# Graph diffusion, gated experts, edge tensor products and grouped sparse feed-forward

A Trainium2 kernel in raw Bass, and a series of changes to it. Each change is traced through the code, then its result is given.

The kernel normalises 256 rows of 512 features, applies a three-step graph diffusion and a gated feed-forward layer, forms products of gathered node segments and edge segments along NP paths, and ends in a grouped sparse feed-forward layer. The 34 edge tiles run in blocks of 10, 14 and 10, and each path selects 32-column segments by numbers unpacked from words held in registers. In the first two blocks, some products are made wholly by the vector engine, while the others, and all of the last block, are first scaled by the scalar engine; both go through 12 rotating slots. The tensor engine sums the kept tiles in PSUM, the vector engine adds the rest in SBUF, and one-hot matmuls scatter both back to the nodes. Explicit semaphores such as `scaled`, `mults`, `psums`, `sums` and `row_in` order the engines and DMAs.

## The inputs

The reference program's inputs, by name, type and shape:

~~~text
x: float32 [256, 512]
src: int32 [4352]
dst: int32 [4352]
edge_attr_512: float32 [4352, 512]
L0_gnn_W: float32 [512, 512]
L0_gnn_b: float32 [512]
L0_gnn_diffusion_weights: float32 [4]
L0_ffn_Wr: float32 [512, 4]
L0_ffn_br: float32 [4]
L0_ffn_Wgate: float32 [4, 512, 4]
L0_ffn_bgate: float32 [4, 4]
L0_ffn_W1: float32 [16, 512, 64]
L0_ffn_W3: float32 [16, 512, 64]
L0_ffn_W2: float32 [16, 64, 512]
L1_gnn_path_coeffs: float32 [64]
L1_gnn_path_indices: int32 [64, 3]
L1_ffn_controller: float32 [512, 16, 4]
L1_ffn_f1: float32 [512, 16, 4, 32]
L1_ffn_f2: float32 [16, 4, 32, 512]
~~~

## The kernel

This version passes the check below. Parts that the changes do not touch are left out, as marked.

~~~python
import concourse.bass as bass
from concourse import mybir
from contextlib import ExitStack
def graph_and_experts(nc, x, src, dst, edge, gnn_w, gnn_b, diff_w, wr, br, wgate, bgate,
                      w1, w3, w2, coef, paths, ctrl, f1, f2, out):
    F32, BF16, I32 = mybir.dt.float32, mybir.dt.bfloat16, mybir.dt.int32
    ALU, ACT, AX = mybir.AluOpType, mybir.ActivationFunctionType, mybir.AxisListType
    P = 128
    N, D = x.shape
    H = N // P
    KC = D // P
    E = src.shape[0]
    T = E // P
    NP = coef.shape[0]
    U = 32
    NS = D // U
    G = wr.shape[1]
    EX = wgate.shape[1]
    HC = w2.shape[0] // P
    STEPS = diff_w.shape[0] - 1
    TG = 16
    NG = N // TG
    ES = ctrl.shape[1]
    FC = f2.shape[0] // P
    EQ = ES // FC
    FE = P // EQ
    PH = P // TG
    ROWQ = 4
    RQ = P // ROWQ
    EQX = EX // ROWQ
    QF = FC // EQ
    GR = 32 // TG
    NR = P // 32
    BLOCKS = [10, 14, 10]
    FIRST = [0, 10, 24]
    KEPT = [8, 6, 4]
    PT = 4
    PE_TILES = 7
    EARLY_CLEAR = 4
    PT2 = [k - PT for k in KEPT]
    ROW_PATHS = -(-NP // 3)
    COL_PATHS = -(-NP // 6)
    assert NS ** 6 <= 2 ** 24
    LEAD, REST_LEAD = 6, 11
    NB = len(BLOCKS)
    QT = -(-PE_TILES // 4)
    BMAX = max(BLOCKS)
    LATE = FIRST[2]
    SLOTS = 12
    OWN_SLOTS, XN_SLOTS, PART_SLOTS = 5, 2, 3
    DR = 5
    BEHIND = 14
    DIRECT = [16, 16, 0]
    SPLIT = 5
    OH_A, OH_B = 5, 9
    assert sum(BLOCKS) == T and STEPS == 3
    with ExitStack() as ctx:
        def sb(name, shape, dt=F32):
            return ctx.enter_context(nc.sbuf_tensor(name, shape, dt))
        def sem(name):
            return ctx.enter_context(nc.semaphore(name))
        psum = ctx.enter_context(nc.psum_tensor("psum", [P, 8 * 512], F32))
        bank = [psum[:, i * 512:(i + 1) * 512] for i in range(8)]
        def path_sums(k):
            return psum[:, bass.ds(k * PT + 4 * 512, PT * U)]
        def more_sums(b, k):
            return psum[:, bass.ds(k * PT2[b], PT2[b] * U)]
        xs = sb("xs", [P, H, D])
        xn = sb("xn", [P, H, D])
        edges = sb("edges", [P, T, D])
        src_t = sb("src_t", [P, H, PE_TILES * P], BF16)
        xn_rows = nc.dram_tensor("xn_rows", [N, D], F32, kind="Internal").ap()
        big = sb("big", [P, (2 * BLOCKS[0] + BLOCKS[1] + BLOCKS[1] - KEPT[1]) * D + T * N // 2 + 2 * T + 3 * NP])
# ... lines 74 to 89 left out
        def extra_slots(room, n):
            return room[:, 0:n * BMAX * U].rearrange("p (s t u) -> p s t u", s=n, u=U)
# ... lines 92 to 96 left out
        def slot(n):
            return slots[n % SLOTS]
        def direct(b, p):
            return p < DIRECT[b]
        def carve(base, dt_size=4):
# ... lines 102 to 185 left out
        def load_words(engine, lo, n):
            regs = [engine.alloc_register(f"{engine.engine.name}_word{load_words.made + i}") for i in range(n)]
            load_words.made += n
            engine.load(regs, path_w[0:1, lo:lo + n])
            return [engine.snap(r, donate=True, min_val=0, max_val=NS ** 6 - 1) for r in regs]
        load_words.made = 0
        def moved(engine, value, top):
            reg = engine.alloc_register(f"{engine.engine.name}_moved{load_words.made}")
            load_words.made += 1
            engine.reg_mov(reg, value)
            return engine.snap(reg, donate=True, min_val=0, max_val=top)
        def move_word(engine, words, i):
            words[i] = moved(engine, words[i], NS ** 6 - 1)
        def column(word, field):
            v = word
            if field:
                v = v // NS ** field
            if field < 5:
                v = v % NS
            return nc.s_assert_within(v * U, 0, (NS - 1) * U,
                                      skip_runtime_bounds_check_because="segment numbers are below the segments")
        def first_column(words, p):
            return column(words[p % ROW_PATHS], 2 * (p // ROW_PATHS))
        def out_column(words, p):
            return column(words[p % ROW_PATHS], 2 * (p // ROW_PATHS) + 1)
        def single_column(words, p):
            return column(words[p // 6], p % 6)
        def scatter_order(b):
            tiles = [FIRST[b] + i % BLOCKS[b] for i in range(KEPT[b], KEPT[b] + BLOCKS[b])]
            return [(FIRST[b] + i, t) for i, t in enumerate(tiles)]
        def tile_sums(b, t):
            i = t - FIRST[b]
            return kept_sums[b][:, i, :] if i < KEPT[b] else rest_sums[b][:, i - KEPT[b], :]
        def scatter_paths(b):
            n = BLOCKS[b - 1] if b else 0
            return [1 + i * (NP - 4) // n for i in range(n)]
        scatter_tile = {n: t for b in range(NB) for n, t in scatter_order(b)}
        split_tiles = [t for _, t in scatter_order(NB - 1)][BLOCKS[NB - 1] - SPLIT:]
        def gather_bank(t):
            return bank[(0, 1, 2, 4, 5, 6, 7, 3)[t % 8]]
        def copied_before(t):
            return (t + 1) // 2
        def sum_banks(b):
            return [4, 5, 6, 7] + list(range(PT2[b]))
        def banks_before(b):
            return sum(len(sum_banks(i)) for i in range(b))
        def rows_bank(q, h):
            return bank[(6, 7, 0, 1, 2, 3, 4, 5)[H * q + h]]
        def f2_sb(c):
            return f2_lo[:, c, :] if c < 6 else f2_hi[:, c - 6, :]
# ... lines 236 to 274 left out
        def halves(ap):
            return ap.rearrange("(h p) f -> p h f", p=P)
        def rows(ap):
            return ap.rearrange("(c p) n -> p c n", p=P)
        edge_v = edge.rearrange("(p t) f -> p t f", p=P)
        @block.sync
        def _(sp):
# ... lines 282 to 312 left out
            for i in range(0, 6, 2):
                sp.wait_ge(mults, NP * (NB - 1) + 44 + 3 * i)
                sp.dma_start(f2_lo[:, i:i + 2, :], rows(f2)[:, i:i + 2, :]).then_inc(f2_in, 16)
            sp.wait_ge(mults, NP * NB)
            sp.dma_start(f2_hi, rows(f2)[:, 6:FC, :]).then_inc(f2b_in, 16)
            for h in range(H):
# ... lines 319 to 322 left out
        def _(pool):
            def eye_of(ap, base, made_at):
                pool.wait_ge(made, made_at)
                return nc.gpsimd.affine_select(out=ap, in_=ap, compare_op=ALU.not_equal, fill=1.0, base=base,
                                               pattern=[[-1, ap.shape[-1]]], channel_multiplier=1)
            nc.gpsimd.memset(ident[:], 0.0).then_inc(made, 1)
            nc.gpsimd.memset(ident_b, 0.0).then_inc(made, 1)
            nc.gpsimd.memset(eye, 0.0).then_inc(made, 1)
            nc.gpsimd.memset(zero_b[:], 0.0).then_inc(const, 1)
            nc.gpsimd.iota(iota_b[:], pattern=[[1, N]], base=0, channel_multiplier=0,
                           allow_small_or_imprecise_dtypes=True).then_inc(const, 1)
            nc.gpsimd.iota(node_id[:], pattern=[[P, H]], base=0, channel_multiplier=1,
                           allow_small_or_imprecise_dtypes=True).then_inc(const, 1)
            nc.gpsimd.memset(eps[:], 1e-5).then_inc(const, 1)
            eye_of(ident[:], 0, 1).then_inc(const, 1)
            eye_of(ident_b, 0, 2).then_inc(const, 1)
            for h in range(H):
                eye_of(eye[:, h, :], P * h, 3).then_inc(const, 1)
            pool.wait_ge(xn_ready, 2 * H)
            nc.gpsimd.memset(spread, 0.0).then_inc(made, 1)
            for j in range(ROWQ):
                pool.wait_ge(made, 4 + j)
                nc.gpsimd.affine_select(out=spread, in_=spread, compare_op=ALU.not_equal, fill=1.0, base=-j * (RQ + EQX),
                                        pattern=[[-1, EQX], [0, HC * P // EX]], channel_multiplier=1)\
                    .then_inc(sel_ready if j == ROWQ - 1 else made, 1)
            def gather_rows(b):
                if b == 0:
                    pool.wait_ge(xn_out, 16 * H)
                if b >= 2:
                    pool.wait_ge(mults, NP * (b - 1))
                for i in range(0 if b else PE_TILES, BLOCKS[b]):
                    nc.gpsimd.indirect_dma_start(
                        out=x1g[b % 2][:, i, :], out_offset=None, in_=xn_rows,
                        in_offset=bass.IndirectOffsetOnAxis(ap=idx_i[:, 0, FIRST[b] + i:FIRST[b] + i + 1], axis=0))\
                        .then_inc(row_in[b], 16)
            pool.wait_ge(cnt_ps, 1)
            nc.gpsimd.memset(rest_sums[0], 0.0).then_inc(cleared[0], 1)
            nc.gpsimd.memset(rest_sums[1][:, EARLY_CLEAR:, :], 0.0).then_inc(cleared[1], 1)
            gather_rows(0)
            gather_rows(1)
            gather_rows(2)
            pool.wait_ge(sums, NP * NB)
            pool.wait_ge(mults, NP * NB)
            nc.gpsimd.memset(select, 0.0).then_inc(made, 1)
            nc.gpsimd.iota(tie.rearrange("p (g t) -> p g t", t=TG), pattern=[[0, PH], [1, TG]], base=0,
                           channel_multiplier=0, allow_small_or_imprecise_dtypes=True).then_inc(sel_ready, 1)
            se_v = select.rearrange("k (c g e) -> k c g e", g=PH, e=EQ)
            for h in range(H):
                pool.wait_ge(made, 8 + h)
                nc.gpsimd.affine_select(out=se_v, in_=se_v, compare_op=ALU.not_equal, fill=1.0, base=-ES * h,
                                        pattern=[[-EQ, FC], [0, PH], [-1, EQ]], channel_multiplier=1)\
                    .then_inc(sel_ready if h else made, 1)
        @block.scalar
        def _(act):
            def root_of_variance(n, h):
                act.wait_ge(var_ready, H * n + h + 1)
                nc.scalar.activation(root[:, h:h + 1], mv[:, h, 1:2], ACT.Sqrt, bias=eps[:]).then_inc(root_ready, 1)
            def copy_xnT(stage, to):
                act.wait_ge(xnT_ps, 2 * stage + 1)
                nc.scalar.activation(to[:, 0:2, :].rearrange("p c n -> p (c n)"), bank[0], ACT.Copy)\
                    .then_inc(xnT_ready, 1)
            act.wait_ge(const, 4)
            def copy_broadcast(lo, hi):
                for q in range(lo, hi):
                    n = min(4, PE_TILES - 4 * q) * P
                    act.wait_ge(bc_ps, q + 1)
                    nc.scalar.activation(src_bc[:, q * 512:q * 512 + n], bank[6 + q % 2][:, 0:n], ACT.Copy)\
                        .then_inc(bc_copied, 1)
# ... lines 391 to 418 left out
            def copy_gathered(t):
                act.wait_ge(gat_ps, t + 1)
                nc.scalar.activation(x1g[0][:, t, :], gather_bank(t), ACT.Copy).then_inc(gathered, 1)
            def one_hot(n):
                if n >= DR:
                    act.wait_ge(scattered, n - DR + 1)
                nc.scalar.activation(dst_oh[:, n % DR, :], dst_ohb[:, scatter_tile[n], :], ACT.Copy).then_inc(dst_made, 1)
            def scattered_at(n):
                b = max(i for i in range(NB) if FIRST[i] <= n)
                return NP * (b + 1) + scatter_paths(b + 1)[n - FIRST[b]]
            words = []
            def scale(n):
# ... lines 431 to 434 left out
                if p == DIRECT[b]:
                    act.wait_ge(edge_in[b], 16 if b < NB - 1 else 16 * (BLOCKS[b] // 2))
                if b and (p % 6 == 0 or p == DIRECT[b]):
                    move_word(act, words, p // 6)
                act.wait_ge(psums, n + 1 - SLOTS)
                act.wait_ge(sums, n + 1 - SLOTS)
                nc.scalar.activation(slot(n)[:, 0:BLOCKS[b], :],
                                     edges[:, FIRST[b]:FIRST[b] + BLOCKS[b], bass.ds(single_column(words, p), U)],
                                     ACT.Copy, scale=coef_b[:, p:p + 1]).then_inc(scaled, 1)
            def copy_sums(b, lo, hi):
                if b >= 2:
                    act.wait_ge(scattered, FIRST[b - 1])
                for i, q in enumerate(sum_banks(b)[lo:hi], lo):
                    act.wait_ge(block_ps, banks_before(b) + i + 1)
                    if i < PT:
                        nc.scalar.activation(
                            kept_sums[b][:, 0:PT, i * P:(i + 1) * P].rearrange("p t (k u) -> p k t u", u=U),
                            bank[q].rearrange("p (k t u) -> p k t u", t=PT, u=U), ACT.Copy).then_inc(block_out, 1)
                    else:
                        w = D // PT2[b]
                        nc.scalar.activation(
                            kept_sums[b][:, PT:KEPT[b], (i - PT) * w:(i - PT + 1) * w].rearrange("p t (k u) -> p k t u", u=U),
                            bank[q].rearrange("p (k t u) -> p k t u", t=PT2[b], u=U), ACT.Copy).then_inc(block_out, 1)
            act.wait_ge(small_in, 16 * 5)
            act.wait_ge(onehot, 2 * T)
            for n in range(DR):
                one_hot(n)
            for t in range(0, PE_TILES, 2):
                copy_gathered(t)
            for n in range(NP * NB):
                b, p = n // NP, n % NP
                if b == 1 and p == 0:
                    copy_sums(0, 0, 8)
                if b == 2 and p == 0:
                    act.wait_ge(scattered, FIRST[1])
                    for i in range(BLOCKS[b] - KEPT[b]):
                        nc.scalar.activation(rest_sums[b][:, i, :], zero_b[:, 0:1].broadcast_to([P, D]), ACT.Copy)\
                            .then_inc(cleared[b], 1)
                for m in range(DR, T - SPLIT):
                    if scattered_at(m - DR) + BEHIND == n:
# ... lines 475 to 509 left out
        def _(dve):
            links = [0]
            lns = [0]
            def link(ins):
                links[0] += 1
                ins.then_inc(chain, 1)
                dve.wait_ge(chain, links[0])
            def variance(h):
                link(nc.vector.bn_stats(out=stats[:, h, :], in_=xs[:, h, :]))
                nc.vector.bn_aggr(out=mv[:, h, :], in_=stats[:, h, :]).then_inc(var_ready, 1)
            def normalise(h):
                lns[0] += 1
                dve.wait_ge(root_ready, lns[0])
                link(nc.vector.reciprocal(rstd[:, h:h + 1], root[:, h:h + 1]))
                nc.vector.tensor_scalar(xn[:, h, :], xs[:, h, :], mv[:, h, 0:1], rstd[:, h:h + 1],
                                        ALU.subtract, ALU.mult).then_inc(xn_ready, 1)
            def copy_xnT(stage, to):
                dve.wait_ge(xnT_ps, 2 * stage + 2)
                nc.vector.tensor_copy(to[:, 2:4, :].rearrange("p c n -> p (c n)"), bank[1]).then_inc(xnT_ready, 1)
            def one_hots(lo, hi):
                for t in range(lo, hi):
                    nc.vector.tensor_scalar(src_oh[:, t, :], iota_b[:], idx_f[:, 0, t:t + 1], None, ALU.is_equal)\
                        .then_inc(onehot, 1)
                    nc.vector.tensor_scalar(dst_ohb[:, t, :], iota_b[:], idx_f[:, 1, t:t + 1], None, ALU.is_equal)\
                        .then_inc(onehot, 1)
# ... lines 535 to 551 left out
            def src_one_hots(lo, hi):
                for q in range(lo, hi):
                    n = min(4, PE_TILES - 4 * q) * P
                    dve.wait_ge(bc_copied, q + 1)
                    for h in range(H):
                        nc.vector.tensor_scalar(src_t[:, h, q * 512:q * 512 + n], src_bc[:, q * 512:q * 512 + n],
                                                node_id[:, h:h + 1], None, ALU.is_equal).then_inc(src_made, 1)
# ... lines 559 to 569 left out
            for h in range(H):
                nc.vector.tensor_scalar(cmat[:, h, :], adj[:, h, :], rinv[:, h, :], None, ALU.mult).then_inc(cmat_ready, 1)
            link(nc.vector.tensor_scalar(series2, adj, dw_b[:, 2:3], None, ALU.mult))
            dve.wait_ge(h_ps, 1)
# ... lines 574 to 576 left out
            for h in range(H):
                nc.vector.scalar_tensor_tensor(out=series2[:, h, :], in0=bank[1][:, h * N:(h + 1) * N], scalar=dw_b[:, 3:4],
                                               in1=series2[:, h, :], op0=ALU.mult, op1=ALU.add).then_inc(series2_ready, 1)
            nc.vector.tensor_scalar(series, adj, dw_b[:, 1:2], None, ALU.mult).then_inc(chain, 1)
            nc.vector.tensor_scalar(w0sum, rsum, dw_b[:, 0:1], None, ALU.mult).then_inc(chain, 1)
            links[0] += 2
            dve.wait_ge(chain, links[0])
            for h in range(H):
                link(nc.vector.scalar_tensor_tensor(out=series[:, h, :], in0=eye[:, h, :], scalar=w0sum[:, h, :],
                                                    in1=series[:, h, :], op0=ALU.mult, op1=ALU.add))
            dve.wait_ge(h_ps, 2)
            nc.vector.tensor_tensor(cur[:, 1, :], bank[3], bias_b, ALU.add).then_inc(h_ready, 1)
            dve.wait_ge(s3_ps, 1)
            for h in range(H):
                nc.vector.tensor_tensor(series[:, h, :], series[:, h, :], bank[4][:, h * N:(h + 1) * N], ALU.add)\
                    .then_inc(series_ready, 1)
            for h in range(H):
                dve.wait_ge(relu_done, h + 1)
                link(nc.vector.tensor_tensor(xs[:, h, :], xs[:, h, :], xn[:, h, :], ALU.add))
# ... lines 596 to 600 left out
            R = H * (1 + G)
            sm = [0]
            def room(n):
                v = small[:, sm[0]:sm[0] + n]
                sm[0] += n
                return v
# ... lines 607 to 619 left out
            def pairs():
                return room(R * G * G).rearrange("p (r i j) -> p r i j", i=G, j=G)
# ... lines 622 to 657 left out
            def pack_paths():
                def part(lo, n):
                    return path_w[:, lo:lo + n].rearrange("o (n k) -> o n k", k=1)
                dve.wait_ge(path_in, 16)
                for field in range(1, 6):
                    for at, count, every in ((0, ROW_PATHS, 2), (ROW_PATHS, COL_PATHS, 1), (ROW_PATHS + COL_PATHS, COL_PATHS, 1)):
# ... lines 664 to 670 left out
                        last = nc.vector.scalar_tensor_tensor(
                            out=part(at, n), in0=path_i[:, more.start:more.stop:more.step, k:k + 1], scalar=float(NS ** field),
                            in1=part(at, n) if field > 1 else path_i[:, first.start:first.stop:first.step, k0:k0 + 1],
                            op0=ALU.mult, op1=ALU.add)
                        last.then_inc(packed if field == 5 else chain, 1)
                    if field < 5:
                        links[0] += 3
                        dve.wait_ge(chain, links[0])
            def hidden(c):
                dve.wait_ge(gated, c + 1)
                nc.vector.tensor_tensor(hT[:, c, :], gate[c % 2], bank[2 + c % 4][:, N:2 * N], ALU.mult).then_inc(hid, 1)
            for c in range(HC):
                if c == 2:
# ... lines 684 to 689 left out
                for j in {5: (0, 1, 2), 7: (3,)}.get(c, ()):
                    dve.wait_ge(tw_ps, j + 1)
                    dve.wait_ge(hid, 2 * j + 2)
                    v = hT[:, 2 * j:2 * j + 2, :].rearrange("p c n -> p (c n)")
                    nc.vector.tensor_tensor(v, v, bank[(0, 1, 6, 7)[j]], ALU.mult).then_inc(hid_w, 1)
            for h in range(H):
                dve.wait_ge(down_ps, h + 1)
                nc.vector.tensor_tensor(xs[:, h, :], xs[:, h, :], bank[2 + h], ALU.add).then_inc(x2_ready, 1)
                dve.wait_ge(x2_ready, h + 1)
                variance(h)
                normalise(h)
                for k in range(2):
                    dve.wait_ge(part_a, 2 * h + k + 1)
                    dve.wait_ge(xn_ready, 2 * H + h + 1)
                    if k:
                        dve.wait_ge(part_r, 2 * h + 1)
                    nc.vector.tensor_tensor((rest, xparts[:, 2])[k][:, h, :], (xn, rest)[k][:, h, :], xparts[:, k, h, :], ALU.subtract)\
                        .then_inc(part_r, 1)
            nc.vector.memset(rest_sums[1][:, 0:EARLY_CLEAR, :], 0.0).then_inc(cleared[1], 1)
            dve.wait_ge(packed, 3)
            words = [load_words(dve, 0, ROW_PATHS + -(-DIRECT[0] // 6))]
            for t in range(1, PE_TILES, 2):
                dve.wait_ge(gat_ps, t + 1)
                nc.vector.tensor_copy(x1g[0][:, t, :], gather_bank(t)).then_inc(gathered_odd, 1)
            dve.wait_ge(gathered_odd, PE_TILES // 2)
            words += [[None] * len(words[0]) for _ in range(1, NB)]
            def product_columns(n):
                b, p = divmod(n, NP)
                if b and p < ROW_PATHS:
                    words[b][p] = moved(dve, words[b - 1][p], NS ** 6 - 1)
                cols = [first_column(words[b], p)]
                if direct(b, p):
                    if b and p % 6 == 0:
                        words[b][ROW_PATHS + p // 6] = moved(dve, words[b - 1][ROW_PATHS + p // 6], NS ** 6 - 1)
                    cols.append(single_column(words[b][ROW_PATHS:], p))
                return [moved(dve, c, (NS - 1) * U) for c in cols]
            def multiply(n, cols):
                b, p = divmod(n, NP)
                tiles, xg = BLOCKS[b], x1g[b % 2]
                if p == 0:
                    if b == 0:
                        dve.wait_ge(gathered, copied_before(PE_TILES))
                        dve.wait_ge(xn_out, 16 * H)
                    dve.wait_ge(row_in[b], 16 * (tiles if b else tiles - PE_TILES))
                    if DIRECT[b]:
                        dve.wait_ge(edge_in[b], 16)
                v = slot(n)[:, 0:tiles, :]
                if direct(b, p):
                    if n >= SLOTS:
                        dve.wait_ge(psums, n + 1 - SLOTS)
                    nc.vector.scalar_tensor_tensor(
                        out=v, in0=xg[:, 0:tiles, bass.ds(cols[0], U)], scalar=coef_b[:, p:p + 1],
                        in1=edges[:, FIRST[b]:FIRST[b] + tiles, bass.ds(cols[1], U)], op0=ALU.mult, op1=ALU.mult).then_inc(mults, 1)
                    return
                dve.wait_ge(scaled, sum(not direct(*divmod(m, NP)) for m in range(n + 1)))
                nc.vector.tensor_tensor(v, xg[:, 0:tiles, bass.ds(cols[0], U)], v, ALU.mult).then_inc(mults, 1)
            def add(n):
                b, p = divmod(n, NP)
                if p == 0:
                    dve.wait_ge(mults, n + 1)
                    dve.wait_ge(cleared[b], b + 1 if b < NB - 1 else BLOCKS[b] - KEPT[b])
                if n:
                    dve.wait_ge(sums, n)
                v = rest_sums[b][:, :, bass.ds(out_column(words[b], p), U)]
                nc.vector.tensor_tensor(v, v, slot(n)[:, KEPT[b]:BLOCKS[b], :], ALU.add).then_inc(sums, 1)
            multiply(0, product_columns(0))
            cols = product_columns(1)
            for n in range(NP * NB):
                if n + 1 < NP * NB:
                    multiply(n + 1, cols)
                if n + 2 < NP * NB:
                    cols = product_columns(n + 2)
                add(n)
            for i in range(SPLIT + 1):
                if i < SPLIT:
                    v = tile_sums(NB - 1, split_tiles[i])
                    dve.wait_ge(hi_done, i + 1)
                    nc.vector.tensor_tensor(v, v, sum_parts[:, i, 0, :], ALU.subtract).then_inc(left_done, 1)
                if i:
                    dve.wait_ge(mid_done, i)
                    nc.vector.tensor_tensor(sum_parts[:, i - 1, 2, :], tile_sums(NB - 1, split_tiles[i - 1]),
                                            sum_parts[:, i - 1, 1, :], ALU.subtract).then_inc(lo_done, 1)
            dve.wait_ge(mults, NP * NB)
            def fold(to, of, k):
                return nc.vector.tensor_reduce(to.rearrange("p (e o) -> p e o", o=1), of.rearrange("p (a e) -> p e a", e=k), AX.X,
                                               ALU.add)
            def count_runs(to, of, k):
                return nc.vector.tensor_reduce(to.rearrange("p (e o) -> p e o", o=1), of.rearrange("p (e a) -> p e a", e=k), AX.X,
                                               ALU.add)
# ... lines 779 to 783 left out
            nc.vector.tensor_copy(set_wide.rearrange("p (e f) -> p e f", f=FE),
                                  set_of.rearrange("p (e o) -> p e o", o=1).broadcast_to([P, EQ, FE])).then_inc(row_masks, 1)
            nc.vector.tensor_copy(group_wide.rearrange("p (g t) -> p g t", t=TG),
                                  row_group.rearrange("p (g o) -> p g o", o=1).broadcast_to([P, PH, TG])).then_inc(row_masks, 1)
            for h in range(H):
                dve.wait_ge(half_done, h + 1)
                nc.vector.tensor_tensor(xs[:, h, :], xs[:, h, :], bank[2 + h], ALU.add).then_inc(x3_ready, 1)
                if h:
                    normalise(h - 1)
                dve.wait_ge(x3_ready, h + 1)
                variance(h)
            normalise(H - 1)
            copy_xnT(2, xnT2)
            dve.wait_ge(sel_ready, 3)
            dve.wait_ge(lg_ps, 1)
            link(nc.vector.scalar_tensor_tensor(out=logit, in0=tie, scalar=1e-6 / (TG - 1), in1=bank[4][:, 0:P],
                                                op0=ALU.mult, op1=ALU.add))
            lg = logit.rearrange("p (g t) -> p g t", t=TG)
            tp = top.rearrange("p (g o) -> p g o", o=1)
            link(nc.vector.tensor_reduce(tp, lg, AX.X, ALU.max))
            nc.vector.tensor_tensor(permT.rearrange("p (g t) -> p g t", t=TG), lg, tp.broadcast_to([P, PH, TG]), ALU.is_equal)\
                .then_inc(perm_ready, 1)
# ... lines 806 to 813 left out
            for i in range(1, H * NR, 2):
                dve.wait_ge(y_ps, i + 1)
                nc.vector.tensor_copy(yT[:, :, :, 8 * i:8 * i + 8].rearrange("p k c n -> p (k c) n"),
                                      bank[i].rearrange("p (a n) -> p a n", n=GR * EQ)).then_inc(y_odd, 1)
            for h in range(H):
                dve.wait_ge(pf_ps, h + 1)
                nc.vector.tensor_tensor(
                    back[:, h], bank[h].rearrange("p (a n) -> p a n", n=P),
                    group_wide.rearrange("p (a n) -> p a n", a=1).broadcast_to([P, QF, P]), ALU.mult).then_inc(back_ready, 1)
            for k in range(2):
                dve.wait_ge(in_ps, k + 1)
                nc.vector.scalar_tensor_tensor(
                    out=hid_x[:, k], in0=bank[2 + k].rearrange("p (a n) -> p a n", n=P), scalar=0.0,
                    in1=set_wide.rearrange("p (a n) -> p a n", a=1).broadcast_to([P, EQ, P]),
                    op0=ALU.max, op1=ALU.mult).then_inc(hid_made, 1)
            for q in range(QF):
                dve.wait_ge(rows_ps, H * q + 2)
# ... lines 831 to 835 left out
        def _(pe):
            mm = nc.tensor.matmul
            def keep_warm(to, n):
                for _ in range(n):
                    mm(to[:, 0:N], zero_b[:], iota_b[:], start=True, stop=True)
            def transpose_xn(stage):
                for h in range(H):
                    if stage:
                        keep_warm(bank[5], ((34, 6), (18, 12))[stage - 1][h])
                    pe.wait_ge(xn_ready, H * (stage if stage < 2 else 3) + h + 1)
                    for kc in range(KC):
                        last = nc.tensor.transpose(bank[kc // 2][:, (kc % 2) * N + h * P:(kc % 2) * N + (h + 1) * P],
                                                   xn[:, h, kc * P:(kc + 1) * P], ident[:])
                        if h == H - 1 and kc % 2 == 1:
                            last.then_inc(xnT_ps, 1)
                if stage:
                    keep_warm(bank[5], 8)
                pe.wait_ge(xnT_ready, 2 * (stage + 1))
            pe.wait_ge(const, 4 + 2 + H)
            pe.wait_ge(idx_ready, 2)
            def broadcast(q):
                if q >= 2:
                    pe.wait_ge(bc_copied, q - 1)
                for t in range(4 * q, min(4 * q + 4, PE_TILES)):
                    last = mm(bank[6 + q % 2][:, (t % 4) * P:(t % 4 + 1) * P], src_b[:, t:t + 1].broadcast_to([P, P]),
                              ident_b, start=True, stop=True)
                last.then_inc(bc_ps, 1)
            def count(lo, hi):
                for t in range(lo, hi):
                    pe.wait_ge(onehot, 2 * (t + 1))
                    for h in range(H):
                        last = mm(bank[4 + h][:, 0:N], src_oh[:, t, h * P:(h + 1) * P], dst_ohb[:, t, :],
                                  start=t == 0, stop=t == T - 1)
                if hi == T:
                    last.then_inc(cnt_ps, 1)
            for q in range(QT):
                if q == QT - 1:
                    keep_warm(bank[3], 16)
                broadcast(q)
            count(0, OH_B)
            transpose_xn(0)
            pe.wait_ge(w_in, 16)
            def project(h, lo, hi):
                for kc in range(lo, hi):
                    last = mm(bank[2 + h], xnT[:, kc, h * P:(h + 1) * P], w_sb[:, kc, :], start=kc == 0, stop=kc == KC - 1)
                if hi == KC:
                    last.then_inc(h_ps, 1)
            def square(to, left, right, done, ready):
                for h in range(H):
                    for c in range(H):
                        pe.wait_ge(ready, c + 1)
                        last = mm(to[:, h * N:(h + 1) * N], left[:, c, h * P:(h + 1) * P], right[:, c, :],
                                  start=c == 0, stop=c == H - 1)
                last.then_inc(done, 1)
# ... lines 890 to 903 left out
            pe.wait_ge(h_ready, H)
            pe.wait_ge(bc_copied, QT)
            for h in range(H):
                for c in range(H):
# ... lines 908 to 943 left out
            for h in range(H):
# ... lines 945 to 948 left out
                last.then_inc(down_ps, 1)
            def gather_part(t, h, k):
                last = mm(gather_bank(t), src_t[:, h, t * P:(t + 1) * P], xparts[:, k, h, :],
                          start=h == 0 and k == 0, stop=h == H - 1 and k == 2)
                if h == H - 1 and k == 2:
                    last.then_inc(gat_ps, 1)
            def scatter(b, n, t):
                if n == FIRST[b]:
                    pe.wait_ge(sums, NP * (b + 1))
                if t == FIRST[b] or n == 0:
                    pe.wait_ge(block_out, banks_before(b + 1))
                pe.wait_ge(dst_made, n + 1)
                for h in range(H):
                    last = mm(bank[2 + h], dst_oh[:, n % DR, h * P:(h + 1) * P], tile_sums(b, t), start=n == 0, stop=False)
                last.then_inc(scattered, 1)
            def scatter_split(i):
                pe.wait_ge(lo_done, i + 1)
                for h in range(H):
                    for k in range(3):
                        last = mm(bank[2 + h], dst_ohb[:, split_tiles[i], h * P:(h + 1) * P], sum_parts[:, i, k, :],
                                  start=False, stop=i == SPLIT - 1 and k == 2)
                    if i == SPLIT - 1:
                        last.then_inc(half_done, 1)
            pe.wait_ge(src_made, 2 * QT)
            pe.wait_ge(part_a, 2)
            pe.wait_ge(part_r, 2)
            pe.wait_ge(x2_ready, 1)
            for t in range(PE_TILES):
                for k in range(3):
                    gather_part(t, 0, k)
            for k in range(3):
                pe.wait_ge((part_a, part_a, part_r)[k], (3, 4, 4)[k])
                for t in range(PE_TILES):
                    gather_part(t, 1, k)
            pe.wait_ge(packed, 3)
            words = load_words(pe, ROW_PATHS + COL_PATHS, COL_PATHS)
            for b in range(NB):
                scatters = scatter_order(b - 1) if b else []
                scatter_at = scatter_paths(b)
                if b == 0:
                    pe.wait_ge(x2_ready, H)
                    pe.wait_ge(gathered, copied_before(PE_TILES))
                    pe.wait_ge(gathered_odd, PE_TILES // 2)
                for i, q in enumerate(sum_banks(b)):
                    if b:
                        pe.wait_ge(block_out, banks_before(b - 1) + i + 1)
                    mm(bank[q], zero_b[:], dst_ohb[:, 0:2, :].rearrange("p t n -> p (t n)"), start=True, stop=False)
                    for _ in range(2 if b else 0):
                        mm(bank[4][:, 0:N], zero_b[:], iota_b[:], start=False, stop=False, skip_group_check=True)
                for p in range(NP):
                    if b and p % 6 == 0:
                        move_word(pe, words, p // 6)
                    to = single_column(words, p)
                    pe.wait_ge(mults, NP * b + p + 1)
                    product = slot(NP * b + p)
                    last = mm(path_sums(to), ident[:], product[:, 0:PT].rearrange("p t u -> p (t u)"),
# ... lines 1005 to 1021 left out
            pe.wait_ge(ctrl_in, 16)
            for kc in range(KC):
                for h in range(H):
                    last = mm(bank[4][h * ES:(h + 1) * ES, 0:P], ctrl_sb[:, kc, :], xnT2[:, kc, h * P:(h + 1) * P],
                              start=kc == 0, stop=kc == KC - 1)
            last.then_inc(lg_ps, 1)
            keep_warm(bank[7], 14)
            pe.wait_ge(perm_ready, 1)
            nc.tensor.transpose(bank[5][:, 0:P], permT, ident[:]).then_inc(pt_ps, 1)
            keep_warm(bank[7], 5)
            pe.wait_ge(bd_ready, GR)
            for h in range(H):
                for kc in range(KC):
                    for r in range(NR):
                        last = mm(bank[NR * h + r][:, kc * P:(kc + 1) * P], xn[32 * r:32 * r + 32, h, kc * P:(kc + 1) * P],
                                  perm_r[32 * r:32 * r + 32, h].rearrange("p c g e -> p (c g e)"), start=True, stop=True)
                        if kc == KC - 1:
                            last.then_inc(y_ps, 1)
# ... lines 1040 to 1047 left out
                        last.then_inc(pf_ps, 1)
            pe.wait_ge(y_even, 2)
            keep_warm(bank[2], 10)
            pe.wait_ge(y_even, H * NR // 2)
            pe.wait_ge(y_odd, H * NR // 2)
            pe.wait_ge(f1_in, 16 * 2 * KC)
            for k in range(2):
                for i in range(EQ):
                    for kc in range(KC):
                        for j in range(2):
                            c = 8 * k + 2 * i + j
                            last = mm(bank[2 + k][64 * j:64 * j + 64, i * P:(i + 1) * P], yT[:, kc, c, :],
                                      f1_sb[:, kc, c * P:(c + 1) * P], start=kc == 0, stop=kc == KC - 1)
                last.then_inc(in_ps, 1)
            for k in range(2):
                if k:
                    keep_warm(bank[6], 4)
                pe.wait_ge(hid_made, k + 1)
                for i in range(EQ):
                    last = nc.tensor.transpose(bank[4 + k][:, i * P:(i + 1) * P], hid_x[:, k, i, :], ident[:])
                last.then_inc(hidT_ps, 1)
            keep_warm(bank[6], 2)
            pe.wait_ge(f2_in, 16 * 3)
            pe.wait_ge(f2b_in, 16)
            pe.wait_ge(back_ready, H)
            for q in range(QF):
                pe.wait_ge(bd_made, q // 2 + 1)
                for h in range(H):
                    for j in range(EQ):
                        c = EQ * q + j
                        last = mm(rows_bank(q, h)[j * FE:(j + 1) * FE, :], hid_bd[:, c, h * FE:(h + 1) * FE], f2_sb(c),
                                  start=True, stop=True)
                    last.then_inc(rows_ps, 1)
            for h in range(H):
# ... lines 1082 to 1085 left out
def kernel(**inputs):
# ... lines 1087 to 1090 left out
    E, D, HID = a["L0_ffn_W1"].shape
# ... lines 1092 to 1102 left out
    args = [nc.dram_tensor(f"in_{k}", v.shape, mybir.dt.from_np(v.dtype), kind="ExternalInput").ap()
            for k, v in arrays.items()]
    out = nc.dram_tensor("out", a["x"].shape, mybir.dt.float32, kind="ExternalOutput").ap()
# ... lines 1106 to 1109 left out
~~~

## The check

Each version is built for the chip and then run in the instruction-level simulator with its race detector on. The run must end, and the outputs must be finite and agree with the reference within bounds. A version can fail by a data race (a PSUM bank conflict among them), a semaphore race, a deadlock, NaN or inf, wrong values, a read of memory that it has not written, or a refusal by the build. The simulator fills memory that was never written with NaN and refuses most reads of bytes that still belong to an earlier tile.

## Change 1, to the kernel above

~~~diff
--- before.py
+++ after.py
@@ -50,6 +50,7 @@
     OWN_SLOTS, XN_SLOTS, PART_SLOTS = 5, 2, 3
     DR = 5
     BEHIND = 14
+    FLIGHT = 2
     DIRECT = [16, 16, 0]
     SPLIT = 5
     OH_A, OH_B = 5, 9
@@ -62,9 +63,10 @@
         psum = ctx.enter_context(nc.psum_tensor("psum", [P, 8 * 512], F32))
         bank = [psum[:, i * 512:(i + 1) * 512] for i in range(8)]
         def path_sums(k):
-            return psum[:, bass.ds(k * PT + 4 * 512, PT * U)]
+            return psum[:, 4 * 512:].rearrange("p (s e) -> p s e", e=PT * U)[:, bass.ds(k, 1), :].rearrange("p o e -> p (o e)")
         def more_sums(b, k):
-            return psum[:, bass.ds(k * PT2[b], PT2[b] * U)]
+            n = PT2[b] * U
+            return psum[:, 0:NS * n].rearrange("p (s e) -> p s e", e=n)[:, bass.ds(k, 1), :].rearrange("p o e -> p (o e)")
         xs = sb("xs", [P, H, D])
         xn = sb("xn", [P, H, D])
         edges = sb("edges", [P, T, D])
@@ -202,8 +204,10 @@
                 v = v // NS ** field
             if field < 5:
                 v = v % NS
-            return nc.s_assert_within(v * U, 0, (NS - 1) * U,
+            return nc.s_assert_within(v, 0, NS - 1,
                                       skip_runtime_bounds_check_because="segment numbers are below the segments")
+        def segment(ap, seg):
+            return ap.rearrange("p t (s u) -> p t s u", u=U)[:, :, bass.ds(seg, 1), :].rearrange("p t o u -> p t (o u)")
         def first_column(words, p):
             return column(words[p % ROW_PATHS], 2 * (p // ROW_PATHS))
         def out_column(words, p):
@@ -351,6 +355,8 @@
                 if b >= 2:
                     pool.wait_ge(mults, NP * (b - 1))
                 for i in range(0 if b else PE_TILES, BLOCKS[b]):
+                    if b and i >= FLIGHT:
+                        pool.wait_ge(row_in[b], 16 * (i - FLIGHT + 1))
                     nc.gpsimd.indirect_dma_start(
                         out=x1g[b % 2][:, i, :], out_offset=None, in_=xn_rows,
                         in_offset=bass.IndirectOffsetOnAxis(ap=idx_i[:, 0, FIRST[b] + i:FIRST[b] + i + 1], axis=0))\
@@ -439,7 +445,7 @@
                 act.wait_ge(psums, n + 1 - SLOTS)
                 act.wait_ge(sums, n + 1 - SLOTS)
                 nc.scalar.activation(slot(n)[:, 0:BLOCKS[b], :],
-                                     edges[:, FIRST[b]:FIRST[b] + BLOCKS[b], bass.ds(single_column(words, p), U)],
+                                     segment(edges[:, FIRST[b]:FIRST[b] + BLOCKS[b], :], single_column(words, p)),
                                      ACT.Copy, scale=coef_b[:, p:p + 1]).then_inc(scaled, 1)
             def copy_sums(b, lo, hi):
                 if b >= 2:
@@ -713,18 +719,12 @@
                 nc.vector.tensor_copy(x1g[0][:, t, :], gather_bank(t)).then_inc(gathered_odd, 1)
             dve.wait_ge(gathered_odd, PE_TILES // 2)
             words += [[None] * len(words[0]) for _ in range(1, NB)]
-            def product_columns(n):
+            def multiply(n):
                 b, p = divmod(n, NP)
                 if b and p < ROW_PATHS:
                     words[b][p] = moved(dve, words[b - 1][p], NS ** 6 - 1)
-                cols = [first_column(words[b], p)]
-                if direct(b, p):
-                    if b and p % 6 == 0:
-                        words[b][ROW_PATHS + p // 6] = moved(dve, words[b - 1][ROW_PATHS + p // 6], NS ** 6 - 1)
-                    cols.append(single_column(words[b][ROW_PATHS:], p))
-                return [moved(dve, c, (NS - 1) * U) for c in cols]
-            def multiply(n, cols):
-                b, p = divmod(n, NP)
+                if b and p % 6 == 0 and direct(b, p):
+                    words[b][ROW_PATHS + p // 6] = moved(dve, words[b - 1][ROW_PATHS + p // 6], NS ** 6 - 1)
                 tiles, xg = BLOCKS[b], x1g[b % 2]
                 if p == 0:
                     if b == 0:
@@ -737,12 +737,13 @@
                 if direct(b, p):
                     if n >= SLOTS:
                         dve.wait_ge(psums, n + 1 - SLOTS)
+                    i2 = single_column(words[b][ROW_PATHS:], p)
                     nc.vector.scalar_tensor_tensor(
-                        out=v, in0=xg[:, 0:tiles, bass.ds(cols[0], U)], scalar=coef_b[:, p:p + 1],
-                        in1=edges[:, FIRST[b]:FIRST[b] + tiles, bass.ds(cols[1], U)], op0=ALU.mult, op1=ALU.mult).then_inc(mults, 1)
+                        out=v, in0=segment(xg[:, 0:tiles, :], first_column(words[b], p)), scalar=coef_b[:, p:p + 1],
+                        in1=segment(edges[:, FIRST[b]:FIRST[b] + tiles, :], i2), op0=ALU.mult, op1=ALU.mult).then_inc(mults, 1)
                     return
                 dve.wait_ge(scaled, sum(not direct(*divmod(m, NP)) for m in range(n + 1)))
-                nc.vector.tensor_tensor(v, xg[:, 0:tiles, bass.ds(cols[0], U)], v, ALU.mult).then_inc(mults, 1)
+                nc.vector.tensor_tensor(v, segment(xg[:, 0:tiles, :], first_column(words[b], p)), v, ALU.mult).then_inc(mults, 1)
             def add(n):
                 b, p = divmod(n, NP)
                 if p == 0:
@@ -750,15 +751,12 @@
                     dve.wait_ge(cleared[b], b + 1 if b < NB - 1 else BLOCKS[b] - KEPT[b])
                 if n:
                     dve.wait_ge(sums, n)
-                v = rest_sums[b][:, :, bass.ds(out_column(words[b], p), U)]
+                v = segment(rest_sums[b], out_column(words[b], p))
                 nc.vector.tensor_tensor(v, v, slot(n)[:, KEPT[b]:BLOCKS[b], :], ALU.add).then_inc(sums, 1)
-            multiply(0, product_columns(0))
-            cols = product_columns(1)
+            multiply(0)
             for n in range(NP * NB):
                 if n + 1 < NP * NB:
-                    multiply(n + 1, cols)
-                if n + 2 < NP * NB:
-                    cols = product_columns(n + 2)
+                    multiply(n + 1)
                 add(n)
             for i in range(SPLIT + 1):
                 if i < SPLIT:
~~~

The change makes `column` return segment numbers, selects segments through rearranged views, computes them inside `multiply`, and adds `row_in[b]` waits that limit gathers in flight to `FLIGHT`. Two things are to be checked: whether every user of `column` addresses the same elements as before, and whether each `row_in[b]` wait names a determinate set of finished gathers while several share that semaphore.

`column` now yields s, at most 15, where it yielded 32s. `segment` splits the last axis into groups of U = 32 and takes group s, which is columns 32s to 32s + 31. `path_sums` takes group s of width 128 from column 2048, and `more_sums` takes group s of width 32 * PT2[b]. Both starts equal the former offsets, so the printed users address the same elements.

`gather_rows(1)` issues gathers 0 and 1 with no wait between them, and each ends in `.then_inc(row_in[b], 16)`. At i = 2 the Pool engine waits for `row_in[1]` at 16 * (2 - 2 + 1) = 16, while the two together bring it to 32. The Trainium skill's page "DMA: Bandwidth & Descriptors" says that a later DMA's engine completions can fill the count for an earlier one. Gather 1 can therefore satisfy a wait meant for gather 0, which is a semaphore race.

Block 2 repeats the fault, but `gather_rows(2)` runs afterwards. No data would be harmed on a chip: each gather fills its own tile, and the vector engine waits for the full 16 * 14 = 224 in block 1 and 16 * 10 = 160 in block 2.

Verdict: it fails with a semaphore race.

Result: the version failed with a semaphore race.

~~~text
SemaphoreRace: Pool (I-178) waits for semaphore $196 row_in1 >= 16, which can be met by Pool (I-172) (incremented it to 16) and also by Pool (I-175) (incremented it to 32): on hardware the wait may pass after either.
~~~

## Change 2, to the kernel above

~~~diff
--- before.py
+++ after.py
@@ -202,8 +202,10 @@
                 v = v // NS ** field
             if field < 5:
                 v = v % NS
-            return nc.s_assert_within(v * U, 0, (NS - 1) * U,
+            return nc.s_assert_within(v, 0, NS - 1,
                                       skip_runtime_bounds_check_because="segment numbers are below the segments")
+        def segment(ap, seg):
+            return ap.rearrange("p t (s u) -> p t s u", u=U)[:, :, bass.ds(seg, 1), :].rearrange("p t o u -> p t (o u)")
         def first_column(words, p):
             return column(words[p % ROW_PATHS], 2 * (p // ROW_PATHS))
         def out_column(words, p):
~~~

The change makes `column` return a segment number bounded by `NS - 1` rather than that number times `U`, and defines a helper `segment`. Two things are to be checked: whether every user of `column`, including `bass.ds(single_column(words, p), U)` and `path_sums(to)`, applies the result in the unit it now has, and whether the bounds declared through `moved` hold for the new values.

`column` now returns s, from 0 to 15, and no user of it is altered; `segment` has no caller. `bass.ds(single_column(words, p), U)` on `edges` counts its start in columns, so s = 5 selects columns 5 to 36, while that segment lies at 160 to 191. The `x1g` slices in `multiply` and the `rest_sums` slice in `add` shift in the same way.

`path_sums(to)` starts at `k * PT + 4 * 512`, which is now 2048 + 4s instead of 2048 + 128s. Its 128-column windows overlap and end by column 2236, inside `bank[4]`. Banks 5 to 7 receive no path products and keep the zeros of the opening matmul, yet `copy_sums` copies all four banks as separate segments into `kept_sums`.

`moved(dve, c, (NS - 1) * U)` declares a top of 480, and every value up to 15 satisfies it. The slices end by column 47 of 512, so every access is legal and reads written data. The kernel builds and finishes, but the message sums scattered into `bank[2 + h]` and added to `xs` are wrong.

Verdict: it gives wrong values.

Result: the version gave wrong values.

~~~text
output 0 (256, 512): relative error 1.174e+00 (under 2e-2 is asked for); farthest at (0, 28): 135.10545349121094 for -11.988525390625
~~~

## Change 3, to the kernel above

~~~diff
--- before.py
+++ after.py
@@ -50,6 +50,7 @@
     OWN_SLOTS, XN_SLOTS, PART_SLOTS = 5, 2, 3
     DR = 5
     BEHIND = 14
+    FLIGHT = 2
     DIRECT = [16, 16, 0]
     SPLIT = 5
     OH_A, OH_B = 5, 9
@@ -62,9 +63,10 @@
         psum = ctx.enter_context(nc.psum_tensor("psum", [P, 8 * 512], F32))
         bank = [psum[:, i * 512:(i + 1) * 512] for i in range(8)]
         def path_sums(k):
-            return psum[:, bass.ds(k * PT + 4 * 512, PT * U)]
+            return psum[:, 4 * 512:].rearrange("p (s e) -> p s e", e=PT * U)[:, bass.ds(k, 1), :].rearrange("p o e -> p (o e)")
         def more_sums(b, k):
-            return psum[:, bass.ds(k * PT2[b], PT2[b] * U)]
+            n = PT2[b] * U
+            return psum[:, 0:NS * n].rearrange("p (s e) -> p s e", e=n)[:, bass.ds(k, 1), :].rearrange("p o e -> p (o e)")
         xs = sb("xs", [P, H, D])
         xn = sb("xn", [P, H, D])
         edges = sb("edges", [P, T, D])
@@ -202,8 +204,10 @@
                 v = v // NS ** field
             if field < 5:
                 v = v % NS
-            return nc.s_assert_within(v * U, 0, (NS - 1) * U,
+            return nc.s_assert_within(v, 0, NS - 1,
                                       skip_runtime_bounds_check_because="segment numbers are below the segments")
+        def segment(ap, seg):
+            return ap.rearrange("p t (s u) -> p t s u", u=U)[:, :, bass.ds(seg, 1), :].rearrange("p t o u -> p t (o u)")
         def first_column(words, p):
             return column(words[p % ROW_PATHS], 2 * (p // ROW_PATHS))
         def out_column(words, p):
@@ -439,7 +443,7 @@
                 act.wait_ge(psums, n + 1 - SLOTS)
                 act.wait_ge(sums, n + 1 - SLOTS)
                 nc.scalar.activation(slot(n)[:, 0:BLOCKS[b], :],
-                                     edges[:, FIRST[b]:FIRST[b] + BLOCKS[b], bass.ds(single_column(words, p), U)],
+                                     segment(edges[:, FIRST[b]:FIRST[b] + BLOCKS[b], :], single_column(words, p)),
                                      ACT.Copy, scale=coef_b[:, p:p + 1]).then_inc(scaled, 1)
             def copy_sums(b, lo, hi):
                 if b >= 2:
@@ -713,18 +717,12 @@
                 nc.vector.tensor_copy(x1g[0][:, t, :], gather_bank(t)).then_inc(gathered_odd, 1)
             dve.wait_ge(gathered_odd, PE_TILES // 2)
             words += [[None] * len(words[0]) for _ in range(1, NB)]
-            def product_columns(n):
+            def multiply(n):
                 b, p = divmod(n, NP)
                 if b and p < ROW_PATHS:
                     words[b][p] = moved(dve, words[b - 1][p], NS ** 6 - 1)
-                cols = [first_column(words[b], p)]
-                if direct(b, p):
-                    if b and p % 6 == 0:
-                        words[b][ROW_PATHS + p // 6] = moved(dve, words[b - 1][ROW_PATHS + p // 6], NS ** 6 - 1)
-                    cols.append(single_column(words[b][ROW_PATHS:], p))
-                return [moved(dve, c, (NS - 1) * U) for c in cols]
-            def multiply(n, cols):
-                b, p = divmod(n, NP)
+                if b and p % 6 == 0 and direct(b, p):
+                    words[b][ROW_PATHS + p // 6] = moved(dve, words[b - 1][ROW_PATHS + p // 6], NS ** 6 - 1)
                 tiles, xg = BLOCKS[b], x1g[b % 2]
                 if p == 0:
                     if b == 0:
@@ -737,12 +735,13 @@
                 if direct(b, p):
                     if n >= SLOTS:
                         dve.wait_ge(psums, n + 1 - SLOTS)
+                    i2 = single_column(words[b][ROW_PATHS:], p)
                     nc.vector.scalar_tensor_tensor(
-                        out=v, in0=xg[:, 0:tiles, bass.ds(cols[0], U)], scalar=coef_b[:, p:p + 1],
-                        in1=edges[:, FIRST[b]:FIRST[b] + tiles, bass.ds(cols[1], U)], op0=ALU.mult, op1=ALU.mult).then_inc(mults, 1)
+                        out=v, in0=segment(xg[:, 0:tiles, :], first_column(words[b], p)), scalar=coef_b[:, p:p + 1],
+                        in1=segment(edges[:, FIRST[b]:FIRST[b] + tiles, :], i2), op0=ALU.mult, op1=ALU.mult).then_inc(mults, 1)
                     return
                 dve.wait_ge(scaled, sum(not direct(*divmod(m, NP)) for m in range(n + 1)))
-                nc.vector.tensor_tensor(v, xg[:, 0:tiles, bass.ds(cols[0], U)], v, ALU.mult).then_inc(mults, 1)
+                nc.vector.tensor_tensor(v, segment(xg[:, 0:tiles, :], first_column(words[b], p)), v, ALU.mult).then_inc(mults, 1)
             def add(n):
                 b, p = divmod(n, NP)
                 if p == 0:
@@ -750,15 +749,12 @@
                     dve.wait_ge(cleared[b], b + 1 if b < NB - 1 else BLOCKS[b] - KEPT[b])
                 if n:
                     dve.wait_ge(sums, n)
-                v = rest_sums[b][:, :, bass.ds(out_column(words[b], p), U)]
+                v = segment(rest_sums[b], out_column(words[b], p))
                 nc.vector.tensor_tensor(v, v, slot(n)[:, KEPT[b]:BLOCKS[b], :], ALU.add).then_inc(sums, 1)
-            multiply(0, product_columns(0))
-            cols = product_columns(1)
+            multiply(0)
             for n in range(NP * NB):
                 if n + 1 < NP * NB:
-                    multiply(n + 1, cols)
-                if n + 2 < NP * NB:
-                    cols = product_columns(n + 2)
+                    multiply(n + 1)
                 add(n)
             for i in range(SPLIT + 1):
                 if i < SPLIT:
~~~

The change makes `column` return segment numbers, selects segments through rearranged views, and computes them inside `multiply` instead of ahead of it in `product_columns`. Two things are to be checked: whether `segment`, `path_sums` and `more_sums` address the same elements as the former offsets at every use, and whether each entry of `words[b]` is moved before `multiply` or `add` reads it.

`column` used to yield 32s and now yields s, at most 15. `segment` splits the last axis into groups of U = 32 and takes group s, columns 32s to 32s + 31, which is the former `bass.ds` range. It serves the scalar activation on `edges`, both products in `multiply`, and `add`. `path_sums` started at 2048 + 32s * 4; group s of width 128 in `psum[:, 4 * 512:]` starts at 2048 + 128s. `more_sums` started at 32s * PT2[b], which is where group s of width PT2[b] * U starts.

`words[0]` is loaded before the loop. In later blocks `multiply` moves `words[b][p]` for each p below ROW_PATHS before `first_column` reads index p % ROW_PATHS. Direct products run for p below 16 in blocks 0 and 1, and the moves at p = 0, 6 and 12 precede each read of index p // 6. Block 2 has no direct products and reads no such word.

`add(n)` is issued after `multiply(n)`, so the word that `out_column` reads is set. The diff moves no wait or increment, and none of its lines reads `FLIGHT`.

Verdict: it passes the check.

Result: the version passed the check.

## Change 4, on top of change 3

~~~diff
--- before.py
+++ after.py
@@ -50,7 +50,6 @@
     OWN_SLOTS, XN_SLOTS, PART_SLOTS = 5, 2, 3
     DR = 5
     BEHIND = 14
-    FLIGHT = 2
     DIRECT = [16, 16, 0]
     SPLIT = 5
     OH_A, OH_B = 5, 9
@@ -443,7 +442,7 @@
                 act.wait_ge(psums, n + 1 - SLOTS)
                 act.wait_ge(sums, n + 1 - SLOTS)
                 nc.scalar.activation(slot(n)[:, 0:BLOCKS[b], :],
-                                     segment(edges[:, FIRST[b]:FIRST[b] + BLOCKS[b], :], single_column(words, p)),
+                                     edges[:, FIRST[b]:FIRST[b] + BLOCKS[b], bass.ds(single_column(words, p), U)],
                                      ACT.Copy, scale=coef_b[:, p:p + 1]).then_inc(scaled, 1)
             def copy_sums(b, lo, hi):
                 if b >= 2:
~~~

The change removes the constant `FLIGHT` and has the scalar engine's scaling activation slice `edges` with `bass.ds(single_column(words, p), U)` instead of through `segment`. Two things are to be checked: whether `single_column` returns a value in the unit that this slice of `edges` takes as its start, and whether no remaining code reads `FLIGHT`.

In the version it starts from, `column` ends in `nc.s_assert_within(v, 0, NS - 1, ...)`, so `single_column(words, p)` is a segment number s from 0 to 15. The restored slice `bass.ds(single_column(words, p), U)` acts on the last axis of `edges`, where a start counts columns. It covers columns s to s + 31, while segment s lies at 32s to 32s + 31. For s = 5 the activation reads 5 to 36 instead of 160 to 191; only s = 0 agrees. The largest end is 47 of 512, so the slice is in range and reads loaded data.

`FLIGHT` appears only in its definition. The printed `gather_rows` does not use it, so its removal changes nothing.

With `DIRECT = [16, 16, 0]`, the scaled products are those from p = 16 on in blocks 0 and 1, and all of block 2. After its `scaled` wait, `multiply` combines these wrong edge columns with the correctly chosen `xg` segment. The slots then feed `rest_sums` and the PSUM path sums, and the scatter carries wrong, finite messages into `xs`.

Verdict: it gives wrong values.

Result: the version gave wrong values.

~~~text
output 0 (256, 512): relative error 1.035e+00 (under 2e-2 is asked for); farthest at (5, 313): -38.8912353515625 for 37.58469009399414
~~~
